# A change to a kernel

A Trainium2 kernel in raw Bass. Each change is traced through the code before it is run; then its result is given, and at the end why.

## The inputs

The reference program's inputs, by name, type and shape:

~~~text
x: float32 [16, 128, 256]
ctx_1024: float32 [16, 128, 256]
L0_attn_Q_w: float32 [16, 256, 64]
L0_attn_Q_b: float32 [16, 64]
L0_attn_K_w: float32 [16, 256, 64]
L0_attn_K_b: float32 [16, 64]
L0_attn_V_w: float32 [16, 256, 64]
L0_attn_V_b: float32 [16, 64]
L0_attn_O_w: float32 [16, 64, 256]
L0_attn_O_b: float32 [256]
L0_xattn_Wq: float32 [256, 1024]
L0_xattn_Wkv: float32 [256, 2048]
L0_xattn_Wout: float32 [1024, 256]
L0_xattn_bout: float32 [256]
L0_ffn_gate_w: float32 [8, 256]
L0_ffn_up_w: float32 [8, 256, 256]
L0_ffn_up_b: float32 [8, 256]
L0_ffn_down_w: float32 [8, 256, 256]
L0_ffn_down_b: float32 [8, 256]
L0_ffn_sh_up_w: float32 [256, 256]
L0_ffn_sh_up_b: float32 [256]
L0_ffn_sh_down_w: float32 [256, 256]
L0_ffn_sh_down_b: float32 [256]
~~~

## The kernel

This version passes the check below. Parts that the changes do not touch are left out, as marked.

~~~python
from contextlib import ExitStack
import concourse.bass as bass
from concourse import mybir
F32 = mybir.dt.float32
F32R = mybir.dt.float32r
U32 = mybir.dt.uint32
I32 = mybir.dt.int32
ALU = mybir.AluOpType
ACT = mybir.ActivationFunctionType
AX = mybir.AxisListType
P = 128
SEQS, S, D = 16, 128, 256
HEADS, DH = 16, 64
TOK = SEQS * S
KT = D // P
GROUP = 512
G = TOK // GROUP
GT = GROUP // P
QUADS = HEADS // 4
UNITS = QUADS * G
SLOTS = 2 * UNITS
SPQ = 2 * G
QW = 4 * DH
NX = 9
NE = 8
SCALE = DH ** -0.5
NEG = -1.0e30
EPS = 1e-5
ROOT_GUESS = float(0x5f3759df)
NEWTON = 3
INNER = HEADS * DH
IT = INNER // P
Q, K, V, O = range(4)
PARTS = (slice(Q, V), slice(V, O), slice(O, O + 1))
EPQ = NX // (QUADS - 1)
LAG = 2
CROSS, X2_TURN, ROUTE = 2, 5, 6
FRONT_STEPS = 46
BODY_STEPS = 55
def slices(i, n):
    return slice(i * n, (i + 1) * n)
def decoder_program(nc, x, x_t, ctx_t_in, w_quads, w_cross, w_experts, w_gate, col_bias, row_bias, down_bias,
                    out):
    st = ExitStack()
    with st:
        def sb(name, shape, dt=F32):
            return st.enter_context(nc.sbuf_tensor(name, shape, dt))
        def sem(name):
            return st.enter_context(nc.semaphore(name))
        xt_hi = sb("xt_hi", [P, KT, TOK], F32R)
        xt_lo = sb("xt_lo", [P, KT, TOK], F32R)
        xacc = sb("xacc", [P, TOK // P, D])
        w_raw = sb("w_raw", [P, 4, KT, QW])
        w_hi = sb("w_hi", [P, 4, KT, QW], F32R)
        w_lo = sb("w_lo", [P, 4, KT, QW], F32R)
# ... lines 56 to 58 left out
        ot_hi = sb("ot_hi", [P, 2, GROUP], F32R)
        ot_lo = sb("ot_lo", [P, 2, GROUP], F32R)
# ... lines 61 to 107 left out
        ctx_t = w_flat[:, 2 * GROUP:4 * GROUP].rearrange("p (k n) -> p k n", k=KT)
        x2 = qkv[:, 0:2 * GROUP].rearrange("p (t n) -> p t n", t=GT)
        x2_t = qkv[:, 4 * GROUP:6 * GROUP].rearrange("p (k n) -> p k n", k=KT)
        yacc = qkv[:, 2 * GROUP:4 * GROUP].rearrange("p (t n) -> p t n", t=GT)
        hid = [probs[:, b, :, :] for b in range(2)]
        yout = probs_t[:, :, :].rearrange("p a n -> p (a n)").rearrange("p (t n) -> p t n", t=GT)
        hid_hi = [ot_hi[:, :, :], w_hi[:, 0:2, :, :].rearrange("p a k n -> p a (k n)")]
        hid_lo = [ot_lo[:, :, :], w_lo[:, 0:2, :, :].rearrange("p a k n -> p a (k n)")]
        bank = [st.enter_context(nc.psum_tensor(f"bank{i}", [P, GROUP], F32)) for i in range(8)]
        sc_bank = bank[0:2]
        tr_bank = bank[2:4]
        pv_bank = bank[4]
        pj_bank = bank[5:7]
        up_bank = [bank[0:2], bank[2:4]]
        dn_bank = bank[4:6]
        fr_bank = bank[6:8]
# ... lines 124 to 135 left out
        ex_split = [sem("up_split"), sem("down_split")]
        proj_qk, proj_v, proj_o = sem("proj_qk"), sem("proj_v"), sem("proj_o")
        qk_ready, v_ready, o_added = sem("qk_ready"), sem("v_ready"), sem("o_added")
        scores, masked, exped = sem("scores"), sem("masked"), sem("exped")
        rsum_ready, probs_ready = sem("rsum_ready"), sem("probs_ready")
        transposed, pt_a, pt_b = sem("transposed"), sem("pt_a"), sem("pt_b")
        pv_done, ot_hi_ready, ot_ready = sem("pv_done"), sem("ot_hi_ready"), sem("ot_ready")
        dve_step = sem("dve_step")
        cross_done, cross_used = sem("cross_done"), sem("cross_used")
        x2_ready, x2_tp, x2_t_ready, x2_split = sem("x2_ready"), sem("x2_tp"), sem("x2_t_ready"), sem("x2_split")
        logit_done, shift_ready, exp_ready, comb_ready = (sem("logit_done"), sem("shift_ready"),
                                                          sem("exp_ready"), sem("comb_ready"))
        comb_tp, comb_t_ready = sem("comb_tp"), sem("comb_t_ready")
        bias_done, bias_used = sem("bias_done"), sem("bias_used")
        up_done, silu_done, hid_hi_done, hid_ready = sem("up_done"), sem("silu_done"), sem("hid_hi_done"), sem("hid_ready")
        down_done, down_used, y_ready = sem("down_done"), sem("down_used"), sem("y_ready")
        block = st.enter_context(nc.Block())
        def wait_apart(eng, semaphore, value, *more):
# ... lines 154 to 160 left out
        def v_bias(s):
            return cols[:, bass.ds(s.qo2 * 2 + (2 * IT + s.pp), 1)]
# ... lines 163 to 166 left out
        class Slot:
# ... lines 168 to 181 left out
                s.oproj = s.pp == 1 and (full or p >= 3)
                s.gn = (pl // 2 + 1) % G
                s.qn = t + (pl // 2 + 1) // G
                s.qo2 = t + (pl // 2 - 1) // G
                s.go = (pl // 2 - 1) % G
                s.qo = t + (pl // 2 - 1) // G
            def n(s, per_slot, c):
                return s.t * (SPQ * per_slot) + (s.pl * per_slot + c)
            def u(s, per_unit, c):
                return s.t * (G * per_unit) + (s.pl // 2 * per_unit + c)
        def all_slots(eng, emit, behind={}):
            for p in range(3):
                emit(Slot(0, p))
                behind.get(p, lambda: None)()
            with eng.Fori(0, QUADS - 1) as t:
                for pl in range(3, 3 + SPQ):
                    emit(Slot(t, pl))
            for pl in range(3, SPQ + 2):
                emit(Slot(QUADS - 1, pl))
                behind.get((QUADS - 1) * SPQ + pl, lambda: None)()
        @block.sync
        def _(sp):
            def load_xt(b):
                src = x_t[:, slices(b, GROUP)].rearrange("(k p) n -> p k n", p=P)
                sp.dma_start(xt_raw[b], src).then_inc(in_xt[b], 16)
            load_xt(0)
            for i, part in enumerate(PARTS):
                sp.dma_start(w_raw[:, part, :, :], w_quads[0, :, part, :, :]).then_inc(in_quad[i], 16)
                if i < 2:
                    load_xt(i + 1)
            load_xt(3)
            for b in range(G):
                if b > 0:
                    sp.wait_ge(wvo_step, b)
                sp.dma_start(ex_raw[:, :, :], w_cross[b]).then_inc(in_cross, 16)
                sp.wait_ge(xt_ready, b + 1)
                sp.dma_start(xacc[:, slices(b, GT), :], x[slices(b, GROUP), :].rearrange("(t p) d -> p t d", p=P)
                             ).then_inc(in_x[b], 16)
            sp.wait_ge(wvo_step, G)
            with sp.Fori(1, QUADS) as t:
                for i, part in enumerate(PARTS):
                    sp.wait_ge(w_split[i], t)
                    src = w_quads[bass.ds(t, 1), :, part, :, :].rearrange("o p a k n -> (o p) a k n")
                    sp.dma_start(w_raw[:, part, :, :], src).then_inc(in_raw[i], 16)
                for e3 in range(EPQ):
                    e = t * EPQ + (e3 - EPQ)
                    for i in range(2):
                        src = w_experts[i, bass.ds(e, 1), :, :].rearrange("e p n -> (e p) n")
                        sp.dma_start(ex_raw[:, i, :], src).then_inc(in_ex[i], 16)
                    wait_apart(sp, ex_split[0], e + 1, ex_split[1], e + 1)
            def load_ctx(g):
                src = ctx_t_in[:, bass.ds(g * GROUP, GROUP)].rearrange("(k p) n -> p k n", p=P)
                sp.dma_start(ctx_t, src).then_inc(in_ctx, 16)
            def store(g):
                sp.wait_ge(y_ready, g + 1)
                dst = out[bass.ds(g * GROUP, GROUP), :].rearrange("(t p) d -> p t d", p=P)
                sp.dma_start(dst, yout).then_inc(out_done, 16)
            for i in range(3):
                sp.wait_ge(w_split[i], QUADS)
            load_ctx(0)
            with sp.Fori(0, G - 1) as g:
                sp.wait_ge(cross_done, g * 2 + 2)
                load_ctx(g + 1)
                store(g)
            store(G - 1)
            sp.wait_ge(out_done, 16 * G)
        @block.gpsimd
        def _(pool):
            nc.gpsimd.memset(ident[:, :], 0.0).then_inc(pool_step, 1)
            nc.gpsimd.memset(mask[:, :], 0.0).then_inc(pool_step, 1)
            pool.wait_ge(pool_step, 2)
            nc.gpsimd.affine_select(out=ident[:, :], in_=ident[:, :], compare_op=ALU.not_equal, fill=1.0, base=0,
                                    pattern=[[-1, P]], channel_multiplier=1).then_inc(consts_ready, 1)
            nc.gpsimd.affine_select(out=mask[:, :], in_=mask[:, :], compare_op=ALU.is_ge, fill=NEG, base=0,
                                    pattern=[[-1, P]], channel_multiplier=1).then_inc(consts_ready, 1)
            nc.gpsimd.iota(iota8[:, :, :], pattern=[[0, GT], [1, NE]], base=0, channel_multiplier=0,
                           allow_small_or_imprecise_dtypes=True).then_inc(consts_ready, 1)
            pool.wait_ge(in_bcast, 16)
            for b in range(G):
                tile = xacc[:, slices(b, GT), :]
                pool.wait_ge(in_x[b], 16)
                nc.gpsimd.tensor_tensor(tile, tile, bcast[:, 0:D].unsqueeze(1).to_broadcast([P, GT, D]), ALU.add
                                        ).then_inc(x_ready, 1)
            def split(hi, lo, raw, half, done):
                nc.gpsimd.tensor_copy(hi, raw).then_inc(half, 1)
                pool.wait_ge(half, done[1])
                nc.gpsimd.tensor_tensor(lo, raw, hi.bitcast(F32), ALU.subtract).then_inc(done[0], 1)
            steps_per_quad = len(PARTS) + 2 * EPQ
            def split_part(t, i, step):
                wait_apart(pool, in_raw[i], t * 16, (proj_qk, proj_v, proj_o)[i], t * (G * (4, 2, 2)[i]))
                part = PARTS[i]
                split(w_hi[:, part, :, :], w_lo[:, part, :, :], w_raw[:, part, :, :], pool_half,
                      (w_split[i], (t - 1) * steps_per_quad + step))
            with pool.Fori(1, QUADS) as t:
                split_part(t, 0, 1)
                split_part(t, 1, 2)
                for e3 in range(EPQ):
                    for i, (hi, lo) in enumerate(((up_hi, up_lo), (down_hi, down_lo))):
                        e = t * EPQ + (e3 - EPQ)
                        wait_apart(pool, in_ex[i], e * 16 + 16)
                        split(hi[:, bass.ds(e, 1), :].rearrange("p e n -> p (e n)"),
                              lo[:, bass.ds(e, 1), :].rearrange("p e n -> p (e n)"), ex_raw[:, i, :], pool_half,
                              (ex_split[i], (t - 1) * steps_per_quad + (2 * e3 + i + 3)))
                split_part(t, 2, steps_per_quad)
            with pool.Fori(0, G) as g:
                for e in range(NX):
                    pool.wait_ge(hid_hi_done, g * NX + (e + 1))
                    nc.gpsimd.tensor_tensor(hid_lo[e % 2], hid[e % 2], hid_hi[e % 2].bitcast(F32),
                                            ALU.subtract).then_inc(hid_ready, 1)
        @block.tensor
        def _(pe):
            def project_qk(part, pair, g, o):
                for k in range(KT):
                    mm = three(pe, o, w_hi[:, part, k, slices(pair, P)], w_lo[:, part, k, slices(pair, P)],
                               xt_hi[:, k, slices(g, GROUP)], xt_lo[:, k, slices(g, GROUP)], k == 0, k == KT - 1)
                mm.then_inc(proj_qk, 1)
            def project_v(half, g, o):
# ... lines 299 to 304 left out
            def project_o(half, o):
                for j in range(2):
                    tok = slices(half * 2 + j, P)
                    for k in range(KT):
                        mm = three(pe, o[:, slices(j, D)], ot_hi[:, k, tok], ot_lo[:, k, tok],
                                   w_hi[:, O, k, :], w_lo[:, O, k, :], k == 0, k == KT - 1)
                mm.then_inc(proj_o, 1)
            pe.wait_ge(xt_ready, 1)
            pe.wait_ge(w_split[0], 1)
# ... lines 314 to 322 left out
            def cross_weights(r):
                pe.wait_ge(in_cross, 16 * (r + 1))
                for i in range(2):
                    for m in range(KT):
                        mm = pe.matmul(bank[7][:, slices(m, D)], ex_raw[:, 0, i * D + m * P:i * D + (m + 1) * P],
                                       ex_raw[:, 1, slices(i, D)], start=(r == 0 and i == 0 and m == 0),
                                       stop=(r == G - 1 and i == 1), skip_group_check=True)
                mm.then_inc(wvo_step, 1)
            def slot(s):
                def fill(f):
                    o = pj_bank[0 if s.static == SLOTS + 1 else f % 2][:, :]
                    if s.pp == 0 and s.proj:
                        if f < 2:
                            pe.wait_ge(v_ready, s.u(2, f + 1))
                            if s.static is None or s.static >= 4:
                                pe.wait_ge(o_added, s.u(2, f - 3))
                        else:
                            pe.wait_ge(qk_ready, s.u(4, 4 + f - 1))
                        if f == 0 and s.static is not None and s.gn > 0:
                            pe.wait_ge(xt_ready, s.gn + 1)
                        if f == 0 and s.gn == 0:
                            pe.wait_ge(w_split[0], s.qn + 1)
                        project_qk((Q, K)[f // 2], f % 2, s.gn, o)
                    if s.pp == 1 and f < 2 and s.proj:
                        pe.wait_ge(qk_ready, s.u(4, 4 + 3 + f))
                        if f == 0 and s.gn == 0:
                            pe.wait_ge(w_split[1], s.qn + 1)
                        project_v(f, s.gn, o)
                    if s.oproj and f >= 2:
                        if s.proj:
                            pe.wait_ge(v_ready, s.u(2, 2 + f - 1))
                        elif s.static == SLOTS + 1 and f == 3:
                            pe.wait_ge(o_added, s.u(2, -1))
                        else:
                            pe.wait_ge(o_added, s.u(2, f - 1 - 4))
                        if f == 2:
                            pe.wait_ge(ot_ready, s.u(2, 0))
                            if s.go == 0:
                                pe.wait_ge(w_split[2], s.qo + 1)
                        project_o(f - 2, o)
                def score(h):
                    if h == 0:
                        pe.wait_ge(qk_ready, s.u(4, 4))
                    if s.first > 0 or s.static is None:
                        pe.wait_ge(masked, s.n(8, -4 + 4 * h))
                    for j in range(GT):
                        rows_h = slices(h, DH)
                        mm = pe.matmul(sc_bank[h][:, slices(j, P)], qt[s.ub][rows_h, s.pp, slices(j, P)],
                                       kt[s.ub][rows_h, s.pp, slices(j, P)], start=True, stop=True)
                    mm.then_inc(scores, 1)
# ... lines 373 to 384 left out
                if s.back:
                    turn(1)
                if s.front:
                    score(1)
                fill(1)
                fill(2)
                if s.back:
                    pe.wait_ge(pt_a, s.n(1, 0))
                    pe.wait_ge(pt_b, s.n(1, 0))
                    pe.wait_ge(v_ready, s.u(2, 2 if s.pp == 1 else 0))
                    if s.static is None or s.static >= 2:
                        pe.wait_ge(ot_ready, s.n(1, -1))
                    vb = vv[s.ub if s.pp == 1 else 1 - s.ub]
# ... lines 398 to 403 left out
                fill(3)
            def cross(g, half):
                if half == 0:
                    pe.wait_ge(in_ctx, g * 16 + 16)
                    pe.wait_ge(wvo_ready, 1)
                if isinstance(g, int) and g == 0:
                    o = fr_bank[1]
                    if half == 1:
                        pe.wait_ge(cross_used, 1)
                else:
                    o = fr_bank[half]
                    pe.wait_ge(bias_used, g * 2)
                for j in range(2):
                    for k in range(KT):
                        mm = pe.matmul(o[:, slices(j, D)], ctx_t[:, k, slices(2 * half + j, P)], wvo[:, k, :],
                                       start=(k == 0), stop=(k == KT - 1))
                mm.then_inc(cross_done, 1)
            def x2_turn(g):
                pe.wait_ge(x2_ready, g + 1)
                if isinstance(g, int) and g == 0:
                    pe.wait_ge(o_added, 2 * UNITS - 2)
                for k in range(KT):
                    for j in range(GT):
                        mm = pe.transpose(fr_bank[k][:, slices(j, P)], x2[:, j, slices(k, P)], ident[:, :])
                mm.then_inc(x2_tp, 1)
            def route(g):
                pe.wait_ge(x2_t_ready, g * 2 + 2)
                for j in range(GT):
                    for k in range(KT):
                        mm = pe.matmul(fr_bank[0][:, slices(j, NE)], x2_t[:, k, slices(j, P)], gate[:, k, :],
                                       start=(k == 0), stop=(k == KT - 1))
                mm.then_inc(logit_done, 1)
            def comb_turn(g):
                pe.wait_ge(comb_ready, g + 1)
                for j in range(GT):
                    mm = pe.matmul(fr_bank[1][0:NX, slices(j, P)], comb[:, j, :], ident[:, :], start=True, stop=True)
                mm.then_inc(comb_tp, 1)
            def bias(g):
                pe.wait_ge(comb_t_ready, g + 1)
                for j in range(GT):
                    mm = pe.matmul(fr_bank[j // 2][:, slices(j % 2, D)], comb_t[:, slices(j, P)], down_b[:, :],
                                   start=True, stop=True)
                    if j % 2 == 1:
                        mm.then_inc(bias_done, 1)
            def up(g, e):
                if e == 0:
                    pe.wait_ge(x2_split, g + 1)
                if isinstance(g, int) and g == 0 and e < 2:
                    if e == 0:
                        pe.wait_ge(masked, 8 * SLOTS)
                        pe.wait_ge(pt_a, SLOTS)
                        pe.wait_ge(pt_b, SLOTS)
                        pe.wait_ge(ex_split[0], NX)
                        pe.wait_ge(ex_split[1], NX)
                else:
                    before = {0: 0, 1: -1}.get(e, e - 1)
                    pe.wait_ge(silu_done, g * (2 * NX) + 2 * before)
                for m in range(2):
                    for k in range(KT):
                        c = slice(k * D + m * P, k * D + (m + 1) * P)
                        cols_g = bass.ds(g * GROUP, GROUP)
                        mm = three(pe, up_bank[e % 2][m][:, :], up_hi[:, e, c], up_lo[:, e, c],
                                   xt_hi[:, k, cols_g], xt_lo[:, k, cols_g], k == 0, k == KT - 1)
                    mm.then_inc(up_done, 1)
            def down(g, e):
                pe.wait_ge(hid_ready, g * NX + (e + 1))
                for half in range(2):
                    if isinstance(g, int) and g == 0 and e == 0:
                        if half == 0:
                            pe.wait_ge(ot_ready, SLOTS)
                    else:
                        pe.wait_ge(down_used, g * (2 * NX) + (2 * e - 1 + half))
                    for j in (2 * half, 2 * half + 1):
                        for k in range(KT):
                            mm = three(pe, dn_bank[half][:, slices(j % 2, D)], hid_hi[e % 2][:, k, slices(j, P)],
                                       hid_lo[e % 2][:, k, slices(j, P)], down_hi[:, e, slices(k, D)],
                                       down_lo[:, e, slices(k, D)], k == 0, k == KT - 1)
                    mm.then_inc(down_done, 1)
            def ffn_and_front(g, front):
                for e in range(NX + LAG):
                    if e < NX:
                        up(g, e)
                    if e == 1:
                        comb_turn(g)
                    if e == 2:
                        bias(g)
                    if e >= LAG:
                        down(g, e - LAG)
                    if front and e == CROSS:
                        cross(g + 1, 0)
                        cross(g + 1, 1)
                    if front and e == X2_TURN:
                        x2_turn(g + 1)
                    if front and e == ROUTE:
                        route(g + 1)
            pe.wait_ge(in_small, 32)
            all_slots(pe, slot, {0: lambda: cross_weights(0), 1: lambda: cross_weights(1),
                                 2: lambda: (cross_weights(2), cross_weights(3)),
                                 27: lambda: cross(0, 0), 29: lambda: cross(0, 1), 31: lambda: x2_turn(0),
                                 32: lambda: route(0)})
            ffn_and_front(0, True)
            with pe.Fori(1, G - 1) as g:
                ffn_and_front(g, True)
            ffn_and_front(G - 1, False)
        @block.scalar
        def _(act):
            act.dma_start(cols[:, :], col_bias).then_inc(in_cols, 16)
            act.dma_start(bcast[:, :], row_bias.partition_broadcast(P)).then_inc(in_bcast, 16)
            act.dma_start(down_b[:, :], down_bias).then_inc(in_small, 16)
            act.dma_start(gate[:, :, :], w_gate).then_inc(in_small, 16)
            def split_xt(b):
                act.wait_ge(in_xt[b], 16)
                nc.scalar.activation(xt_hi[:, :, slices(b, GROUP)], xt_raw[b], ACT.Copy).then_inc(xt_hi_ready, 1)
            split_xt(0)
            def take_qk(f, g, quad, ub):
                dst = (qt, kt)[f // 2][ub][:, f % 2, :]
                b = cols[:, bass.ds(quad * 2 + ((f // 2) * IT + f % 2), 1)]
                nc.scalar.activation(dst, pj_bank[f % 2][:, :], ACT.Identity, bias=b).then_inc(qk_ready, 1)
            def take_wvo():
                act.wait_ge(wvo_step, G)
                nc.scalar.activation(wvo[:, :, :], bank[7][:, :].rearrange("p (k n) -> p k n", k=KT), ACT.Copy
                                     ).then_inc(wvo_ready, 1)
            def take_v(f, ub):
                nc.scalar.activation(vv[ub][:, 2 * f:2 * f + 2, :],
                                     pj_bank[f][:, :].rearrange("p (j n) -> p j n", j=2), ACT.Copy).then_inc(v_ready, 1)
            act.wait_ge(in_cols, 16)
            for f in range(4):
                act.wait_ge(proj_qk, f + 1)
                take_qk(f, 0, 0, 0)
            for f in range(2):
                act.wait_ge(proj_v, f + 1)
                take_v(f, 0)
            for b in range(1, G):
                split_xt(b)
            def slot(s):
                def take(f):
                    if s.pp == 0 and s.proj:
                        wait_apart(act, proj_qk, s.u(4, 4 + f + 1))
                        take_qk(f, s.gn, s.qn, 1 - s.ub)
                    if s.pp == 1 and f < 2 and s.proj:
                        act.wait_ge(proj_v, s.u(2, 2 + f + 1))
                        take_v(f, 1 - s.ub)
                def exps(h):
                    for j in range(GT):
                        act.wait_ge(masked, s.n(8, 4 * h + j + 1))
                        tile = probs[:, s.par, h, slices(j, P)]
                        nc.scalar.activation(tile, tile, ACT.Exp, scale=-1.0, bias=negmax[:, s.par, h, j:j + 1],
                                             accum_out=sums[:, s.par, h, j:j + 1]).then_inc(exped, 1)
                if s.evac_o:
                    waits = (pv_done, s.n(1, -1))
                    if s.pp == 0 and (s.static is None or s.static >= 4):
                        waits += (proj_o, s.u(2, -2))
                    wait_apart(act, *waits)
                    nc.scalar.activation(ot_hi[:, s.pp, :], pv_bank[:, :], ACT.Identity, bias=v_bias(s)
                                         ).then_inc(ot_hi_ready, 1)
                if s.front:
                    exps(0)
                take(0)
                if s.back:
                    act.wait_ge(transposed, s.n(2, 0))
                    nc.scalar.activation(probs_t[:, 1, :], tr_bank[1][:, :], ACT.Copy).then_inc(pt_b, 1)
                if s.front:
                    exps(1)
                take(1)
                take(2)
                take(3)
            def take_x2(g):
                act.wait_ge(x2_tp, g + 1)
                for k in range(KT):
                    nc.scalar.activation(x2_t[:, k, :], fr_bank[k][:, :], ACT.Copy).then_inc(x2_t_ready, 1)
            def route_exp(g):
                act.wait_ge(shift_ready, g + 1)
                nc.scalar.activation(expd[:, :, :], shifted[:, :, :], ACT.Exp).then_inc(exp_ready, 1)
            def take_comb(g):
                act.wait_ge(comb_tp, g + 1)
                nc.scalar.activation(comb_t[:, :], fr_bank[1][0:NX, :], ACT.Copy).then_inc(comb_t_ready, 1)
            def hidden(g, e):
                if not (isinstance(g, int) and g == 0 and e < 2):
                    before = {0: 0, 1: -1}.get(e, e - 1)
                    act.wait_ge(hid_ready, g * NX + before)
                for m in range(2):
                    act.wait_ge(up_done, g * (2 * NX) + (2 * e + m + 1))
                    b = 3 * IT + 2 * e + m
                    nc.scalar.activation(hid[e % 2][:, m, :], up_bank[e % 2][m][:, :], ACT.Silu,
                                         bias=cols[:, b:b + 1]).then_inc(silu_done, 1)
                if not (isinstance(g, int) and g == 0 and e < 2):
                    act.wait_ge(down_done, g * (2 * NX) + 2 * before)
                act.wait_ge(silu_done, g * (2 * NX) + (2 * e + 2))
                nc.scalar.activation(hid_hi[e % 2], hid[e % 2], ACT.Copy).then_inc(hid_hi_done, 1)
            def ffn_and_front(g, front):
                for e in range(NX):
                    hidden(g, e)
                    if e == 1:
                        take_comb(g)
                    if front and e == X2_TURN:
                        take_x2(g + 1)
                    if front and e == ROUTE:
                        route_exp(g + 1)
            all_slots(act, slot, {2: take_wvo, 31: lambda: take_x2(0),
                                  33: lambda: route_exp(0)})
            ffn_and_front(0, True)
            with act.Fori(1, G - 1) as g:
                ffn_and_front(g, True)
            ffn_and_front(G - 1, False)
        @block.vector
        def _(dve):
            nc.vector.memset(comb[:, :, :], 1.0).then_inc(dve_step, 1)
            def split_xt(b):
                dve.wait_ge(xt_hi_ready, b + 1)
                hi = xt_hi[:, :, slices(b, GROUP)]
                nc.vector.tensor_tensor(xt_lo[:, :, slices(b, GROUP)], xt_raw[b], hi.bitcast(F32),
                                        ALU.subtract).then_inc(xt_ready, 1)
            def split_part(i):
                part = PARTS[i]
                dve.wait_ge(in_quad[i], 16)
                nc.vector.tensor_copy(w_hi[:, part, :, :], w_raw[:, part, :, :]).then_inc(dve_step, 1)
                dve.wait_ge(dve_step, 2 + i)
                nc.vector.tensor_tensor(w_lo[:, part, :, :], w_raw[:, part, :, :], w_hi[:, part, :, :].bitcast(F32),
                                        ALU.subtract).then_inc(w_split[i], 1)
            split_xt(0)
            split_part(0)
# ... lines 625 to 628 left out
            split_xt(3)
            dve.wait_ge(consts_ready, 3)
            def slot(s):
                def mask_and_max(h):
                    wait_apart(dve, scores, s.n(2, h + 1))
                    for j in range(GT):
                        nc.vector.tensor_tensor_reduce(
                            probs[:, s.par, h, slices(j, P)], sc_bank[h][:, slices(j, P)], mask[:, :], -SCALE, 3.0e38,
                            ALU.add, ALU.min, negmax[:, s.par, h, j:j + 1]).then_inc(masked, 1)
                def normalise(h):
                    dve.wait_ge(exped, s.n(8, 4 * h + 4))
                    nc.vector.reciprocal(rsum[:, h, :], sums[:, s.par, h, :]).then_inc(rsum_ready, 1)
                    dve.wait_ge(rsum_ready, s.n(2, h + 1))
                    tile = probs[:, s.par, h, :].rearrange("p (j k) -> p j k", j=GT)
                    nc.vector.tensor_tensor(tile, tile, rsum[:, h, :].unsqueeze(2).to_broadcast([P, GT, P]), ALU.mult
                                            ).then_inc(probs_ready, 1)
                def add_o(half):
                    dve.wait_ge(proj_o, s.u(2, half - 1))
                    if half == 0 and s.static is None:
                        dve.wait_ge(x_ready, s.go + 1)
                    o = pj_bank[0 if s.static == SLOTS + 1 else half]
                    tile = xacc[:, s.go * GT + 2 * half:s.go * GT + 2 * half + 2, :]
                    nc.vector.tensor_tensor(tile, o[:, :].rearrange("p (j n) -> p j n", j=2), tile,
                                            ALU.add).then_inc(o_added, 1)
                if s.evac_o:
                    dve.wait_ge(ot_hi_ready, s.n(1, -1))
                    nc.vector.scalar_tensor_tensor(out=ot_lo[:, s.pp, :], in0=pv_bank[:, :], scalar=v_bias(s),
                                                   in1=ot_hi[:, s.pp, :].bitcast(F32), op0=ALU.add,
                                                   op1=ALU.subtract).then_inc(ot_ready, 1)
                if s.front:
                    mask_and_max(0)
                if s.back:
                    dve.wait_ge(transposed, s.n(2, -1))
                    nc.vector.tensor_copy(probs_t[:, 0, :], tr_bank[0][:, :]).then_inc(pt_a, 1)
                if s.front:
                    normalise(0)
                    mask_and_max(1)
                if s.oproj:
                    add_o(0)
                if s.front:
                    normalise(1)
                if s.oproj:
                    add_o(1)
            class Chain:
                per_body = BODY_STEPS
                c, g = 1 + len(PARTS), 0
                def step(s, ins, wait=lambda eng, semaphore, value: eng.wait_ge(semaphore, value)):
                    s.c += 1
                    ins.then_inc(dve_step, 1)
                    wait(dve, dve_step, s.g * s.per_body + s.c)
            ch = Chain()
            def statistics(src, st6, m, r):
                for j in range(GT):
                    last = nc.vector.bn_stats(st6[:, j, :], src(j))
                ch.step(last, wait_apart)
                for j in range(GT):
                    last = nc.vector.bn_aggr(m[:, j, :], st6[:, j, :])
                ch.step(last, wait_apart)
                ch.step(nc.vector.tensor_scalar(var_eps[:, :], m[:, :, 1], EPS, None, ALU.add))
                ch.step(nc.vector.tensor_scalar(r[:, :].bitcast(I32), var_eps[:, :].bitcast(I32), -0.5, ROOT_GUESS,
                                                ALU.mult, ALU.add))
                for _ in range(NEWTON):
                    ch.step(nc.vector.tensor_tensor(root_sq[:, :], r[:, :], r[:, :], ALU.mult))
                    ch.step(nc.vector.scalar_tensor_tensor(out=root_sq[:, :], in0=root_sq[:, :], scalar=-0.5,
                                                           in1=var_eps[:, :], op0=ALU.mult, op1=ALU.mult))
                    ch.step(nc.vector.scalar_tensor_tensor(out=r[:, :], in0=root_sq[:, :], scalar=1.5,
                                                           in1=r[:, :], op0=ALU.add, op1=ALU.mult))
            def apply(src, dst, m, r):
                for j in range(GT):
                    last = nc.vector.tensor_scalar(dst[:, j, :], src(j), m[:, j, 0:1], r[:, j:j + 1],
                                                   ALU.subtract, ALU.mult)
                return last
            def tile_of(g):
                def src(j):
                    return xacc[:, bass.ds(g * GT + j, 1), :].rearrange("p t n -> p (t n)")
                return src
            def norm1_stats(g):
                if isinstance(g, int) and g == 0:
                    dve.wait_ge(o_added, 2 * (UNITS - G + 1))
                statistics(tile_of(g), stats, mv, rstd)
            def norm1(g):
                ch.step(apply(tile_of(g), x1, mv, rstd))
                ch.step(nc.vector.tensor_tensor(x1, x1, bcast[:, D:2 * D].unsqueeze(1).to_broadcast([P, GT, D]),
                                                ALU.add))
            def add_cross(g, half):
                dve.wait_ge(cross_done, g * 2 + (half + 1))
                tile = x1[:, 2 * half:2 * half + 2, :]
                o = fr_bank[1 if isinstance(g, int) and g == 0 else half]
                nc.vector.tensor_tensor(tile, o[:, :].rearrange("p (j n) -> p j n", j=2), tile, ALU.add
                                        ).then_inc(cross_used, 1)
            def norm2_stats(g):
                dve.wait_ge(cross_used, g * 2 + 2)
                statistics(lambda j: x1[:, j, :], stats, mv, rstd)
            def norm2(g):
                apply(lambda j: x1[:, j, :], x2, mv, rstd).then_inc(x2_ready, 1)
            def split_x2(g):
                dve.wait_ge(x2_t_ready, g * 2 + 2)
                cols_g = bass.ds(g * GROUP, GROUP)
                ch.step(nc.vector.tensor_copy(xt_hi[:, :, cols_g], x2_t))
                nc.vector.tensor_tensor(xt_lo[:, :, cols_g], x2_t, xt_hi[:, :, cols_g].bitcast(F32), ALU.subtract
                                        ).then_inc(x2_split, 1)
            def best_two(g):
                dve.wait_ge(logit_done, g + 1)
                ch.step(nc.vector.tensor_copy(logits[:, :, :],
                                              fr_bank[0][:, 0:GT * NE].rearrange("p (j e) -> p j e", j=GT)),
                        wait_apart)
                for j in range(GT):
                    last = nc.vector.max(top8[:, j, :], logits[:, j, :])
                ch.step(last)
                top = top8[:, :, 0:1]
                nc.vector.tensor_tensor(shifted[:, :, 0:NE], logits[:, :, :], top.to_broadcast([P, GT, NE]), ALU.subtract)
                nc.vector.tensor_tensor(shifted[:, :, NE:NE + 2], top8[:, :, 0:2], top.to_broadcast([P, GT, 2]),
                                        ALU.subtract).then_inc(shift_ready, 1)
                for j in range(GT):
                    last = nc.vector.max_index(idx8[:, j, :], top8[:, j, :], logits[:, j, :])
                ch.step(last)
                ch.step(nc.vector.tensor_copy(idx2[:, :, :], idx8[:, :, 0:2]))
                for i in range(2):
                    last = nc.vector.tensor_tensor(hot[:, i, :, :], iota8[:, :, :],
                                                   idx2[:, :, i:i + 1].to_broadcast([P, GT, NE]), ALU.is_equal)
                ch.step(last)
            def weigh(g):
                dve.wait_ge(exp_ready, g + 1)
                ch.step(nc.vector.tensor_reduce(zsum[:, :], expd[:, :, 0:NE], AX.X, ALU.add))
                ch.step(nc.vector.reciprocal(rz[:, :], zsum[:, :]))
                ch.step(nc.vector.tensor_tensor(best[:, :, :], expd[:, :, NE:NE + 2],
                                                rz[:, :].unsqueeze(2).to_broadcast([P, GT, 2]), ALU.mult))
                ch.step(nc.vector.tensor_reduce(bsum[:, :], best[:, :, :], AX.X, ALU.add))
                ch.step(nc.vector.tensor_scalar(bsum[:, :], bsum[:, :], 1e-20, None, ALU.add))
                ch.step(nc.vector.reciprocal(rb[:, :], bsum[:, :]))
                ch.step(nc.vector.tensor_tensor(wbest[:, :, :], best[:, :, :],
                                                rb[:, :].unsqueeze(2).to_broadcast([P, GT, 2]), ALU.mult))
                for i in range(2):
                    last = nc.vector.tensor_tensor(hot[:, i, :, :], hot[:, i, :, :],
                                                   wbest[:, :, i:i + 1].to_broadcast([P, GT, NE]), ALU.mult)
                ch.step(last)
                nc.vector.tensor_tensor(comb[:, :, 0:NE], hot[:, 0, :, :], hot[:, 1, :, :], ALU.add
                                        ).then_inc(comb_ready, 1)
            def start_y(g):
                dve.wait_ge(comb_ready, g + 1)
                nc.vector.tensor_copy(comb_f[:, :, :], comb[:, :, :])
                if not (isinstance(g, int) and g == 0):
                    dve.wait_ge(y_ready, g)
                for half in range(2):
                    dve.wait_ge(bias_done, g * 2 + (half + 1))
                    nc.vector.tensor_tensor(yacc[:, 2 * half:2 * half + 2, :],
                                            fr_bank[half][:, :].rearrange("p (j n) -> p j n", j=2),
                                            x2[:, 2 * half:2 * half + 2, :], ALU.add).then_inc(bias_used, 1)
                dve.wait_ge(bias_used, g * 2 + 2)
            def add_expert(g, e):
                for half in range(2):
                    dve.wait_ge(down_done, g * (2 * NX) + (2 * e + half + 1))
                    if e > 0:
                        dve.wait_ge(down_used, g * (2 * NX) + (2 * e - 1 + half))
                    for j in (2 * half, 2 * half + 1):
                        last = nc.vector.scalar_tensor_tensor(
# ... lines 785 to 787 left out
            def finish(g):
                dve.wait_ge(down_used, g * (2 * NX) + 2 * NX)
                statistics(lambda j: yacc[:, j, :], stats3, mv3, rstd3)
                if not (isinstance(g, int) and g == 0):
                    dve.wait_ge(out_done, g * 16)
                apply(lambda j: yacc[:, j, :], yout, mv3, rstd3).then_inc(y_ready, 1)
            def ffn_and_front(g, front):
                ch.g, ch.c = g, FRONT_STEPS
                if front:
                    norm1_stats(g + 1)
                start_y(g)
                if front:
                    norm1(g + 1)
                for e in range(LAG, NX + LAG):
                    add_expert(g, e - LAG)
                    if front and e == CROSS:
                        add_cross(g + 1, 0)
                        add_cross(g + 1, 1)
                        norm2_stats(g + 1)
                    if front and e == CROSS + 1:
                        norm2(g + 1)
                    if front and e == X2_TURN:
                        split_x2(g + 1)
                    if front and e == ROUTE:
                        best_two(g + 1)
                    if front and e == ROUTE + 1:
                        weigh(g + 1)
                finish(g)
                if front:
                    ch.c - FRONT_STEPS == BODY_STEPS or fail(ch.c - FRONT_STEPS)
            def fail(n):
                raise ValueError(f"{n} steps of VectorE per group")
            all_slots(dve, slot, {27: lambda: norm1_stats(0), 28: lambda: (norm1(0), add_cross(0, 0)),
                                  30: lambda: (add_cross(0, 1), norm2_stats(0)), 31: lambda: norm2(0), 32: lambda: split_x2(0),
                                  33: lambda: (best_two(0), weigh(0))})
            dve.wait_ge(o_added, 2 * UNITS)
            ch.c == FRONT_STEPS or fail(ch.c)
            ffn_and_front(0, True)
            with dve.Fori(1, G - 1) as g:
                ffn_and_front(g, True)
            ffn_and_front(G - 1, False)
def kernel(**inputs):
# ... lines 830 to 833 left out
    def heads_in(w):
        return w.reshape(QUADS, 4, KT, P, DH).transpose(0, 3, 2, 1, 4).reshape(QUADS, P, KT, QW)
# ... lines 836 to 839 left out
    up = np.concatenate([a["L0_ffn_up_w"], a["L0_ffn_sh_up_w"][None]])
    down = np.concatenate([a["L0_ffn_down_w"], a["L0_ffn_sh_down_w"][None]])
    up_b = np.concatenate([a["L0_ffn_up_b"], a["L0_ffn_sh_up_b"][None]])
    def by_partition(w):
        return w.reshape(NX, KT, P, D).transpose(0, 2, 1, 3).reshape(NX, P, KT * D)
# ... lines 845 to 861 left out
    aps = {k: nc.dram_tensor(f"in_{k}", v.shape, F32, kind="ExternalInput").ap() for k, v in arrays.items()}
    out = nc.dram_tensor("out_0", (TOK, D), F32, kind="ExternalOutput").ap()
# ... lines 864 to 867 left out
~~~

## The check

Each version is built for the chip and then run in the instruction-level simulator with its race detector on. The run must end, and the outputs must be finite and agree with the reference within bounds. A version can fail by a data race, a semaphore race, a deadlock, NaN or inf, wrong values, a read of memory that it has not written, or a refusal by the build. The simulator fills memory that was never written with NaN and refuses most reads of bytes that still belong to an earlier tile.

## Change 1, to the kernel above

~~~diff
--- before.py
+++ after.py
@@ -35,8 +35,8 @@
 EPQ = NX // (QUADS - 1)
 LAG = 2
 CROSS, X2_TURN, ROUTE = 2, 5, 6
-FRONT_STEPS = 46
-BODY_STEPS = 55
+FRONT_STEPS = 45
+BODY_STEPS = 54
 def slices(i, n):
     return slice(i * n, (i + 1) * n)
 def decoder_program(nc, x, x_t, ctx_t_in, w_quads, w_cross, w_experts, w_gate, col_bias, row_bias, down_bias,
@@ -111,8 +111,8 @@
         yacc = qkv[:, 2 * GROUP:4 * GROUP].rearrange("p (t n) -> p t n", t=GT)
         hid = [probs[:, b, :, :] for b in range(2)]
         yout = probs_t[:, :, :].rearrange("p a n -> p (a n)").rearrange("p (t n) -> p t n", t=GT)
-        hid_hi = [ot_hi[:, :, :], w_hi[:, 0:2, :, :].rearrange("p a k n -> p a (k n)")]
-        hid_lo = [ot_lo[:, :, :], w_lo[:, 0:2, :, :].rearrange("p a k n -> p a (k n)")]
+        hid_hi = [w_hi[:, 0:2, :, :].rearrange("p a k n -> p a (k n)"), ot_hi[:, :, :]]
+        hid_lo = [w_lo[:, 0:2, :, :].rearrange("p a k n -> p a (k n)"), ot_lo[:, :, :]]
         bank = [st.enter_context(nc.psum_tensor(f"bank{i}", [P, GROUP], F32)) for i in range(8)]
         sc_bank = bank[0:2]
         tr_bank = bank[2:4]
@@ -143,6 +143,7 @@
         dve_step = sem("dve_step")
         cross_done, cross_used = sem("cross_done"), sem("cross_used")
         x2_ready, x2_tp, x2_t_ready, x2_split = sem("x2_ready"), sem("x2_tp"), sem("x2_t_ready"), sem("x2_split")
+        x2_hi_ready = sem("x2_hi_ready")
         logit_done, shift_ready, exp_ready, comb_ready = (sem("logit_done"), sem("shift_ready"),
                                                           sem("exp_ready"), sem("comb_ready"))
         comb_tp, comb_t_ready = sem("comb_tp"), sem("comb_t_ready")
@@ -185,6 +186,7 @@
                 s.qo2 = t + (pl // 2 - 1) // G
                 s.go = (pl // 2 - 1) % G
                 s.qo = t + (pl // 2 - 1) // G
+                s.one_bank = s.static is not None and s.static >= SLOTS - 1
             def n(s, per_slot, c):
                 return s.t * (SPQ * per_slot) + (s.pl * per_slot + c)
             def u(s, per_unit, c):
@@ -283,11 +285,25 @@
                               lo[:, bass.ds(e, 1), :].rearrange("p e n -> p (e n)"), ex_raw[:, i, :], pool_half,
                               (ex_split[i], (t - 1) * steps_per_quad + (2 * e3 + i + 3)))
                 split_part(t, 2, steps_per_quad)
-            with pool.Fori(0, G) as g:
+            def x2_lo(g):
+                cols_g = bass.ds(g * GROUP, GROUP)
+                for k in range(KT):
+                    pool.wait_ge(x2_hi_ready, g * 2 + (k + 1))
+                    pool.wait_ge(x2_t_ready, g * 2 + (k + 1))
+                    nc.gpsimd.tensor_tensor(xt_lo[:, k, cols_g], x2_t[:, k, :], xt_hi[:, k, cols_g].bitcast(F32),
+                                            ALU.subtract).then_inc(x2_split, 1)
+            def hidden_lo(g, front):
                 for e in range(NX):
                     pool.wait_ge(hid_hi_done, g * NX + (e + 1))
                     nc.gpsimd.tensor_tensor(hid_lo[e % 2], hid[e % 2], hid_hi[e % 2].bitcast(F32),
                                             ALU.subtract).then_inc(hid_ready, 1)
+                    if front and e == X2_TURN:
+                        x2_lo(g + 1)
+            x2_lo(0)
+            hidden_lo(0, True)
+            with pool.Fori(1, G - 1) as g:
+                hidden_lo(g, True)
+            hidden_lo(G - 1, False)
         @block.tensor
         def _(pe):
             def project_qk(part, pair, g, o):
@@ -330,7 +346,7 @@
                 mm.then_inc(wvo_step, 1)
             def slot(s):
                 def fill(f):
-                    o = pj_bank[0 if s.static == SLOTS + 1 else f % 2][:, :]
+                    o = pj_bank[0 if s.one_bank else f % 2][:, :]
                     if s.pp == 0 and s.proj:
                         if f < 2:
                             pe.wait_ge(v_ready, s.u(2, f + 1))
@@ -351,8 +367,8 @@
                     if s.oproj and f >= 2:
                         if s.proj:
                             pe.wait_ge(v_ready, s.u(2, 2 + f - 1))
-                        elif s.static == SLOTS + 1 and f == 3:
-                            pe.wait_ge(o_added, s.u(2, -1))
+                        elif s.one_bank and (f == 3 or s.static == SLOTS + 1):
+                            pe.wait_ge(o_added, s.u(2, f - 4))
                         else:
                             pe.wait_ge(o_added, s.u(2, f - 1 - 4))
                         if f == 2:
@@ -388,6 +404,9 @@
                     score(1)
                 fill(1)
                 fill(2)
+                if s.static == SLOTS:
+                    route(0)
+                    up(0, 0)
                 if s.back:
                     pe.wait_ge(pt_a, s.n(1, 0))
                     pe.wait_ge(pt_b, s.n(1, 0))
@@ -421,13 +440,14 @@
             def x2_turn(g):
                 pe.wait_ge(x2_ready, g + 1)
                 if isinstance(g, int) and g == 0:
-                    pe.wait_ge(o_added, 2 * UNITS - 2)
+                    pe.wait_ge(o_added, 2 * UNITS - 4)
                 for k in range(KT):
                     for j in range(GT):
                         mm = pe.transpose(fr_bank[k][:, slices(j, P)], x2[:, j, slices(k, P)], ident[:, :])
                 mm.then_inc(x2_tp, 1)
             def route(g):
                 pe.wait_ge(x2_t_ready, g * 2 + 2)
+                pe.wait_ge(x2_hi_ready, g * 2 + 2)
                 for j in range(GT):
                     for k in range(KT):
                         mm = pe.matmul(fr_bank[0][:, slices(j, NE)], x2_t[:, k, slices(j, P)], gate[:, k, :],
@@ -447,14 +467,15 @@
                         mm.then_inc(bias_done, 1)
             def up(g, e):
                 if e == 0:
-                    pe.wait_ge(x2_split, g + 1)
+                    pe.wait_ge(x2_split, g * 2 + 2)
                 if isinstance(g, int) and g == 0 and e < 2:
                     if e == 0:
                         pe.wait_ge(masked, 8 * SLOTS)
+                        pe.wait_ge(ex_split[0], NX)
+                        pe.wait_ge(ex_split[1], NX)
+                    else:
                         pe.wait_ge(pt_a, SLOTS)
                         pe.wait_ge(pt_b, SLOTS)
-                        pe.wait_ge(ex_split[0], NX)
-                        pe.wait_ge(ex_split[1], NX)
                 else:
                     before = {0: 0, 1: -1}.get(e, e - 1)
                     pe.wait_ge(silu_done, g * (2 * NX) + 2 * before)
@@ -471,6 +492,8 @@
                     if isinstance(g, int) and g == 0 and e == 0:
                         if half == 0:
                             pe.wait_ge(ot_ready, SLOTS)
+                        else:
+                            pe.wait_ge(o_added, 2 * UNITS)
                     else:
                         pe.wait_ge(down_used, g * (2 * NX) + (2 * e - 1 + half))
                     for j in (2 * half, 2 * half + 1):
@@ -479,9 +502,9 @@
                                        hid_lo[e % 2][:, k, slices(j, P)], down_hi[:, e, slices(k, D)],
                                        down_lo[:, e, slices(k, D)], k == 0, k == KT - 1)
                     mm.then_inc(down_done, 1)
-            def ffn_and_front(g, front):
+            def ffn_and_front(g, front, started=0):
                 for e in range(NX + LAG):
-                    if e < NX:
+                    if started <= e < NX:
                         up(g, e)
                     if e == 1:
                         comb_turn(g)
@@ -499,9 +522,9 @@
             pe.wait_ge(in_small, 32)
             all_slots(pe, slot, {0: lambda: cross_weights(0), 1: lambda: cross_weights(1),
                                  2: lambda: (cross_weights(2), cross_weights(3)),
-                                 27: lambda: cross(0, 0), 29: lambda: cross(0, 1), 31: lambda: x2_turn(0),
-                                 32: lambda: route(0)})
-            ffn_and_front(0, True)
+                                 27: lambda: cross(0, 0), 28: lambda: cross(0, 1), 30: lambda: x2_turn(0),
+                                 32: lambda: up(0, 1)})
+            ffn_and_front(0, True, started=2)
             with pe.Fori(1, G - 1) as g:
                 ffn_and_front(g, True)
             ffn_and_front(G - 1, False)
@@ -570,6 +593,8 @@
             def take_x2(g):
                 act.wait_ge(x2_tp, g + 1)
                 for k in range(KT):
+                    nc.scalar.activation(xt_hi[:, k, bass.ds(g * GROUP, GROUP)], fr_bank[k][:, :], ACT.Copy
+                                         ).then_inc(x2_hi_ready, 1)
                     nc.scalar.activation(x2_t[:, k, :], fr_bank[k][:, :], ACT.Copy).then_inc(x2_t_ready, 1)
             def route_exp(g):
                 act.wait_ge(shift_ready, g + 1)
@@ -588,10 +613,12 @@
                                          bias=cols[:, b:b + 1]).then_inc(silu_done, 1)
                 if not (isinstance(g, int) and g == 0 and e < 2):
                     act.wait_ge(down_done, g * (2 * NX) + 2 * before)
+                elif e == 1:
+                    act.wait_ge(proj_o, 2 * UNITS)
                 act.wait_ge(silu_done, g * (2 * NX) + (2 * e + 2))
                 nc.scalar.activation(hid_hi[e % 2], hid[e % 2], ACT.Copy).then_inc(hid_hi_done, 1)
-            def ffn_and_front(g, front):
-                for e in range(NX):
+            def ffn_and_front(g, front, started=0):
+                for e in range(started, NX):
                     hidden(g, e)
                     if e == 1:
                         take_comb(g)
@@ -599,9 +626,9 @@
                         take_x2(g + 1)
                     if front and e == ROUTE:
                         route_exp(g + 1)
-            all_slots(act, slot, {2: take_wvo, 31: lambda: take_x2(0),
-                                  33: lambda: route_exp(0)})
-            ffn_and_front(0, True)
+            all_slots(act, slot, {2: take_wvo, 30: lambda: take_x2(0),
+                                  32: lambda: (route_exp(0), hidden(0, 0))})
+            ffn_and_front(0, True, started=1)
             with act.Fori(1, G - 1) as g:
                 ffn_and_front(g, True)
             ffn_and_front(G - 1, False)
@@ -646,7 +673,7 @@
                     dve.wait_ge(proj_o, s.u(2, half - 1))
                     if half == 0 and s.static is None:
                         dve.wait_ge(x_ready, s.go + 1)
-                    o = pj_bank[0 if s.static == SLOTS + 1 else half]
+                    o = pj_bank[0 if s.one_bank else half]
                     tile = xacc[:, s.go * GT + 2 * half:s.go * GT + 2 * half + 2, :]
                     nc.vector.tensor_tensor(tile, o[:, :].rearrange("p (j n) -> p j n", j=2), tile,
                                             ALU.add).then_inc(o_added, 1)
@@ -721,12 +748,6 @@
                 statistics(lambda j: x1[:, j, :], stats, mv, rstd)
             def norm2(g):
                 apply(lambda j: x1[:, j, :], x2, mv, rstd).then_inc(x2_ready, 1)
-            def split_x2(g):
-                dve.wait_ge(x2_t_ready, g * 2 + 2)
-                cols_g = bass.ds(g * GROUP, GROUP)
-                ch.step(nc.vector.tensor_copy(xt_hi[:, :, cols_g], x2_t))
-                nc.vector.tensor_tensor(xt_lo[:, :, cols_g], x2_t, xt_hi[:, :, cols_g].bitcast(F32), ALU.subtract
-                                        ).then_inc(x2_split, 1)
             def best_two(g):
                 dve.wait_ge(logit_done, g + 1)
                 ch.step(nc.vector.tensor_copy(logits[:, :, :],
@@ -806,8 +827,6 @@
                         norm2_stats(g + 1)
                     if front and e == CROSS + 1:
                         norm2(g + 1)
-                    if front and e == X2_TURN:
-                        split_x2(g + 1)
                     if front and e == ROUTE:
                         best_two(g + 1)
                     if front and e == ROUTE + 1:
@@ -818,8 +837,8 @@
             def fail(n):
                 raise ValueError(f"{n} steps of VectorE per group")
             all_slots(dve, slot, {27: lambda: norm1_stats(0), 28: lambda: (norm1(0), add_cross(0, 0)),
-                                  30: lambda: (add_cross(0, 1), norm2_stats(0)), 31: lambda: norm2(0), 32: lambda: split_x2(0),
-                                  33: lambda: (best_two(0), weigh(0))})
+                                  29: lambda: (add_cross(0, 1), norm2_stats(0), norm2(0)),
+                                  32: lambda: (best_two(0), weigh(0))})
             dve.wait_ge(o_added, 2 * UNITS)
             ch.c == FRONT_STEPS or fail(ch.c)
             ffn_and_front(0, True)
~~~

### Trace

1. Hunks in order.
- FRONT_STEPS and BODY_STEPS each fall by 1 (`dve_step`).
- `hid_hi`/`hid_lo`: index 0 becomes `w_hi`/`w_lo` parts Q,K; index 1 becomes `ot_hi`/`ot_lo`.
- New semaphore `x2_hi_ready`.
- `one_bank` covers slots 31, 32 and 33 (PE `fill`, DVE `add_o`, `pj_bank[0]` = bank5).
- Pool gains `x2_lo`, and its group loop is peeled.
- PE: `route(0)` and `up(0, 0)` run inside slot 32, `cross(0, 1)` behind 28, `x2_turn(0)` behind 30, `up(0, 1)` behind 32. Waits change in `x2_turn`, `route`, `up` and `down`.
- ACT: `take_x2` also writes `xt_hi`. `take_x2(0)` runs behind 30, `hidden(0, 0)` behind 32, and a `proj_o` wait is added.
- DVE: `split_x2` is gone, and the front work moves to behind 29 and 32.

2. Constants: G=4, UNITS=16, SLOTS=32, SPQ=8. The last static slots are 27 to 33. `ch.c` starts at 4. `statistics` takes 2+2+9=13 steps and runs twice (26), `norm1` takes 2, `best_two` 5 and `weigh` 8, so 45. A body has 41 plus 13 from `finish`, so 54. Both constants match.

3. Bank5 in slots 31 and 33. Slot 29's halves bring `o_added` to 27 and 28. In slot 31, f=2 takes the else branch: 30+2-5=27, which is bank5's last reader. For f=3, `s.u(2, f - 4)` = 29, slot 31's own `add_o(0)`. In slot 33, f=2 waits 30 and f=3 waits 31. DVE waits `proj_o` 29, 30, 31, 32. Does slot 31's f=3 lock up? DVE reaches `add_o(0)` after `mask_and_max(1)`, whose `score(1)` PE issued before `fill(1)`. No cycle.

4. Can `x2_turn(0)` write bank6 and bank7 behind slot 30? Bank6's last projection is slot 29 f=3, released by `o_added` 28 = `2 * UNITS - 4`. Slots 30 and 32 project nothing, and slot 31 is now bank5 only. Bank7's last reader is `add_cross(0, 1)`, before `norm2(0)` on DVE; `x2_ready` covers it. `cross(0, 1)` behind 28 waits `cross_used` 1, given by DVE behind its slot 28 with no need of PE slot 29.

5. `norm2(0)` behind 29 writes `qkv[:, 0:2 * GROUP]`. The layout of `qt`, `kt` and `vv` over `qkv` is left out. If the first three slabs are buffer 0 (q, k, v), unit 14 uses them. DVE slot 29 has waited for both score increments, so x2 is free. `x2_t` would be `vv[0]`, whose last reader is the PV matmul of slot 30 (`1 - s.ub`). `x2_tp` comes later on PE, where matmuls complete in program order, so ACT's write follows that read. Slots 31 and 32 take `vv[1]`. A layout with `x2_t` over a buffer-1 tile would collide with slot 31; nothing printed shows one, so this stays the residual risk.

6. `take_x2` writes `xt_hi` from PSUM with a Copy into float32r, the same form as `split_xt`'s rounding. All projections reading those columns precede `x2_tp` on PE. Pool then waits `x2_hi_ready` and `x2_t_ready` at 2g+k+1 for k=0,1 and reads only SBUF, as GpSimd must. Per group the counts are 2, 4, 6, 8, and `up` waits `g * 2 + 2`. Can ACT overwrite `x2_t` for g+1 while Pool reads g? `up(g, 0)` waits for both `x2_split` increments before `x2_turn(g + 1)`, and ACT waits for its `x2_tp`. Closed.

7. PE slot 32: `route(0)` writes bank6 after ACT's hi and x2_t reads, both waited. `up(0, 0)` writes banks 0 and 1 after `masked` 256, the last reads of both score banks. It needs Pool `x2_lo(0)`, fed by ACT behind 30, so nothing points back at PE's later work. `up(0, 1)` on banks 2 and 3 waits `pt_a` 32 and `pt_b` 32, the slot 32 copies. The `ex_split` waits at 9 stay in front of `up(0, 0)`.

8. Order behind 32. DVE `best_two(0)` needs `logit_done`, posted in PE slot 32 before PV. ACT `route_exp(0)` needs `shift_ready` from it, and DVE `weigh(0)` needs `exp_ready`. ACT then runs `hidden(0, 0)`, needing `up_done` 1 and 2, both already issued in PE slot 32. PE's slot 33 needs `ot_ready` 32 from ACT then DVE in slot 33; neither precursor waits on PE slot 33. No deadlock.

9. Bytes for `hidden(0, 0)`. `hid[0]` is `probs[:, 0]`, used by even slots if `par` alternates (its line is left out); the turns of slot 31 read it before `up(0, 0)`. `hid[1]` is read by the turns of slot 32, before `up(0, 1)`. `hid_hi[0]` and `hid_lo[0]` are the Q and K weights, last read by `project_qk` no later than slot 28. Shape is [P, 2, 512] on both sides. Had index 0 stayed on `ot_hi`, slot 33 would still need it; the swap avoids that.

10. `hid_hi[1]` = `ot_hi`. ACT waits `proj_o` 32 before writing. That implies PE's reads, and PE waited `ot_ready` 32, which implies DVE's read of `ot_hi`. Pool writes `ot_lo` only after `hid_hi_done` 2. `down(0, 0)` half 0 takes bank4 after `ot_ready` 32; half 1 takes bank5 after `o_added` 32.

11. Middle trip g=1, e=5. PE does `up(5)`, `down(3)`, `x2_turn(2)`. `down(3)` needs `hid_ready` 9+4, already supplied by Pool. ACT `hidden(5)` needs `down_done` 18+8, which is `down(3)`, then runs `take_x2(2)`. Pool finishes e=5, then does `x2_lo(2)`. DVE's `norm2(2)` at e=3 precedes what `down(3)` needs (`down_used` 18+5 and 18+6, given at DVE e=4). At e=6, `route` waits only on ACT. Last trip: `hidden_lo(G - 1, False)` adds no x2 work, and `x2_lo` has run for 0, 1, 2, 3.

12. Neighbours after the removal. DVE loses the wait on `x2_t_ready` but no longer touches `x2_t` or `xt_hi`. Its own x2 write is ordered before `start_y`'s read: `x2_ready` to PE, back by `logit_done`. The next use of `mv`/`rstd` also comes after that wait. Bank7 at `comb_turn` follows ACT's reads by `x2_t_ready`.

13. `started=2` on PE and `started=1` on ACT skip exactly the work already issued; the bodies keep 0. The `elif e == 1` is reached only for g=0. Every `up_done` and `silu_done` count stays in sequence.

14. Weighing: no printed line gives a fault. The riskiest access is ACT's early write of `x2_t` and `xt_hi` behind slot 30, closed by `act.wait_ge(x2_tp, g + 1)` if the hidden slab order is as step 5 takes it. The forecast is a pass.

Verdict before the run: it passes the check (chance of passing: 88 in 100).

### Result

The version passed the check.

## Why change 1 passed

A near version failed with a data race:

~~~text
PsumBankConflict: PSUM bank conflict (core 0): PE WRITE(bank5) and the earlier DVE READ(bank5) both use PSUM bank 5, partitions 0-31, and nothing orders them: the earlier instruction is DVE instruction #820 and engine PE is only synchronized with DVE instructions through #819.
Prior Instruction I-4939 : DVE TensorTensor wait:S[proj_o]>=32 out=[dt.float32@xacc_set+3584:[[4096, 128], [1, 512]]] in=[dt.float32@bank5_set:[[512, 128], [1, 512]], dt.float32@xacc_set+3584:[[4096, 128], [1, 512]]] op=AluOpType.add  update:S[o_added]++1
[cut]
~~~

From that version to this one:

~~~diff
--- before.py
+++ after.py
@@ -493,4 +493,6 @@
                         if half == 0:
                             pe.wait_ge(ot_ready, SLOTS)
+                        else:
+                            pe.wait_ge(o_added, 2 * UNITS)
                     else:
                         pe.wait_ge(down_used, g * (2 * NX) + (2 * e - 1 + half))
~~~

The place most easily broken is bank5 at the turn from attention to experts. `dn_bank` is `bank[4:6]` and `pj_bank[0]` is bank5, so `down(0, 0)` half 1 overwrites what slot 33's `add_o(1)` reads.

In the kernel before the change, `weigh(0)` stood behind slot 33. Its `comb_ready` followed that read on VectorE, and `comb_turn(0)` waits for it before `down(0, 0)`. The change moves `(best_two(0), weigh(0))` behind slot 32, so `comb_ready` now precedes slot 33's adds and proves nothing about them. `hid_ready` 1 does not cover them either.

The passing version adds `pe.wait_ge(o_added, 2 * UNITS)`, value 32, which only `add_o(1)` of slot 33 completes. Half 0 uses bank4, guarded by `ot_ready` 32.

The near version lacks exactly that wait. Its message names the pair: a PE write of bank5 against the VectorE add with `wait:S[proj_o]>=32`, instruction #820. PE is synchronized only through #819, likely `add_o(0)`, because slot 33's f=3 fill waits `o_added` 31.

The deciding rule, from the message and the PSUM page of the Trainium skill, is that two engines touching one bank in the same quadrant must be ordered. The page says the chip raises `PSUM_COLLISION` on an overlap and does not stall. Neither version is shown run on a chip.

The trace in hindsight. The forecast was right. Step 10 decided it: "half 1 takes bank5 after `o_added` 32" is the wait the near version lacks. The trace did not say that moving `weigh(0)` made that wait necessary, and step 14 ranked the early `x2_t` write as riskier. Recounted: 4+26+2+5+8=45 steps, 41+13=54, slot 33 waits `o_added` 30 and 31, slot 31 waits 27 and 29. Step 5 guessed the `qkv` layout and step 9 the alternation of `par`, both in left-out lines. The pass settles both doubts for the simulator: no race or wrong value came from either overlap.

To carry over. When work that posts a semaphore is moved earlier on its engine, list every later access on that engine which the semaphore used to cover for another engine. Check that each bank reused after it, here bank5 from `pj_bank` to `dn_bank`, is still behind a wait that covers the last reader.
